# Edge tiles of the early attention slots moved from two-chunk probability turns to own-block plus side-block turns

A Trainium2 kernel in raw Bass, reviewed for correctness before it was run.

## The reference

~~~python
import numpy as np
import jax
import jax.numpy as jnp
def _softmax(x, axis=-1):
    return jax.nn.softmax(x, axis=axis)
def _gelu(x):
    return jax.nn.gelu(x, approximate=True)
def _silu(x):
    return jax.nn.silu(x)
def _sigmoid(x):
    return jax.nn.sigmoid(x)
def _layernorm(x, axis=-1, eps=1e-05):
    m = jnp.mean(x, axis=axis, keepdims=True)
    v = jnp.var(x, axis=axis, keepdims=True)
    return (x - m) / jnp.sqrt(v + eps)
def _scatter_add(tgt, idx, src, axis=0):
    return tgt.at[idx].add(src)
def _segment_sum(src, seg, n):
    return jax.ops.segment_sum(src, seg, n)
kernel_name = 'mk_xattn_ffn_d1_seqx_r2_bac3b0'
def setup_inputs(seed: int=0):
    np.random.seed(seed)
    _w = jnp.asarray
    def _rec_inputs():
        import jax
        import jax.numpy as jnp
        _rk = jax.random.key(seed)
        x = -0.0002928 + 1 * jax.random.normal(jax.random.fold_in(_rk, 1), (8, 512, 512), jnp.float32)
        _lenS = 512 - jax.random.randint(jax.random.fold_in(_rk, 7), (8,), 0, max(1, 512 // 4) + 1, jnp.int32)
        _lenS2 = 512 - jax.random.randint(jax.random.fold_in(_rk, 8), (8,), 0, max(1, 512 // 4) + 1, jnp.int32)
        _ctx_1024P = jax.random.normal(jax.random.fold_in(_rk, 11), (8, 16, 512), jnp.float32)
        _ctx_1024c = jax.random.dirichlet(jax.random.fold_in(_rk, 511), 0.3 * jnp.ones((16,), jnp.float32), (8, 512))
        _ctx_1024t = jnp.einsum('bsk,bkd->bsd', _ctx_1024c, _ctx_1024P)
        _ctx_1024t = _ctx_1024t * jax.lax.rsqrt(jnp.mean(jnp.square(_ctx_1024t)) + 1e-12) * 0.953939
        ctx_1024 = -1.39393e-06 + 0.999914 * (_ctx_1024t + 0.3 * jax.random.normal(jax.random.fold_in(_rk, 611), (8, 512, 512), jnp.float32))
        return (x, ctx_1024)
    x, ctx_1024 = _rec_inputs()
    def _L0_xattn_setup():
        import jax, jax.numpy as jnp
        import numpy as np
        B, T, N_EMBD, N_HEAD = (2, 1024, 512, 16)
        HEAD = N_EMBD // N_HEAD
        WINDOW = 64
        key = jax.random.key(seed)
        kq, kk, kv, kw = jax.random.split(key, 4)
        q = jax.random.normal(kq, (B, T, N_EMBD), dtype=jnp.float32)
        k = jax.random.normal(kk, (B, T, N_EMBD), dtype=jnp.float32)
        v = jax.random.normal(kv, (B, T, N_EMBD), dtype=jnp.float32)
        W_proj = jax.random.normal(kw, (N_EMBD, N_EMBD), dtype=jnp.float32) * (1.0 / np.sqrt(N_EMBD))
        b_proj = jnp.zeros((N_EMBD,), dtype=jnp.float32)
        return {'q': q, 'k': k, 'v': v, 'W_proj': W_proj, 'b_proj': b_proj}
    _L0_xattn_all = _L0_xattn_setup()
    _L0_xattn_in = {k: v for k, v in _L0_xattn_all.items() if k in ('W_proj', 'b_proj')}
    del _L0_xattn_all
    def _L0_ffn_setup():
        import jax, jax.numpy as jnp
        import numpy as np
        from jax import lax
        T, B, I, M, O = (128, 64, 512, 512, 512)
        def _xavier(key, shape):
            fan_out, fan_in = shape
            limit = float(np.sqrt(6.0 / (fan_in + fan_out)))
            return jax.random.uniform(key, shape, jnp.float32, -limit, limit)
        key = jax.random.key(seed)
        ks = jax.random.split(key, 9)
        x = jax.random.normal(ks[0], (T, B, I), jnp.float32)
        return {'x': x, 'wf': _xavier(ks[1], (M, I)), 'uf': _xavier(ks[2], (M, M)), 'bf': jnp.zeros((M,), jnp.float32), 'wi': _xavier(ks[3], (M, I)), 'ui': _xavier(ks[4], (M, M)), 'bi': jnp.zeros((M,), jnp.float32), 'wc': _xavier(ks[5], (M, I)), 'uc': _xavier(ks[6], (M, M)), 'bc': jnp.zeros((M,), jnp.float32), 'wo': _xavier(ks[7], (O, I)), 'uo': _xavier(ks[8], (O, M)), 'bo': jnp.zeros((O,), jnp.float32), 'in_c': jnp.zeros((M,), jnp.float32)}
    _L0_ffn_all = _L0_ffn_setup()
    _L0_ffn_in = {k: v for k, v in _L0_ffn_all.items() if k in ('wf', 'uf', 'bf', 'wi', 'ui', 'bi', 'wc', 'uc', 'bc', 'wo', 'uo', 'bo', 'in_c')}
    del _L0_ffn_all
    return {'x': x, 'ctx_1024': ctx_1024, 'L0_xattn_W_proj': _L0_xattn_in['W_proj'], 'L0_xattn_b_proj': _L0_xattn_in['b_proj'], 'L0_ffn_wf': _L0_ffn_in['wf'], 'L0_ffn_uf': _L0_ffn_in['uf'], 'L0_ffn_bf': _L0_ffn_in['bf'], 'L0_ffn_wi': _L0_ffn_in['wi'], 'L0_ffn_ui': _L0_ffn_in['ui'], 'L0_ffn_bi': _L0_ffn_in['bi'], 'L0_ffn_wc': _L0_ffn_in['wc'], 'L0_ffn_uc': _L0_ffn_in['uc'], 'L0_ffn_bc': _L0_ffn_in['bc'], 'L0_ffn_wo': _L0_ffn_in['wo'], 'L0_ffn_uo': _L0_ffn_in['uo'], 'L0_ffn_bo': _L0_ffn_in['bo'], 'L0_ffn_in_c': _L0_ffn_in['in_c']}
def reference(x, ctx_1024, L0_xattn_W_proj, L0_xattn_b_proj, L0_ffn_wf, L0_ffn_uf, L0_ffn_bf, L0_ffn_wi, L0_ffn_ui, L0_ffn_bi, L0_ffn_wc, L0_ffn_uc, L0_ffn_bc, L0_ffn_wo, L0_ffn_uo, L0_ffn_bo, L0_ffn_in_c):
    import jax
    import jax.numpy as jnp
    def _L0_xattn_ref(q, k, v, W_proj, b_proj):
        import jax, jax.numpy as jnp
        import numpy as np
        B, T, N_EMBD, N_HEAD = (2, 1024, 512, 16)
        HEAD = N_EMBD // N_HEAD
        WINDOW = 64
        Bsz, Tlen, _ = q.shape
        qh = q.reshape(Bsz, Tlen, N_HEAD, HEAD).transpose(0, 2, 1, 3)
        kh = k.reshape(Bsz, Tlen, N_HEAD, HEAD).transpose(0, 2, 1, 3)
        vh = v.reshape(Bsz, Tlen, N_HEAD, HEAD).transpose(0, 2, 1, 3)
        scale = 1.0 / np.sqrt(HEAD)
        scores = jnp.einsum('bhqd,bhkd->bhqk', qh, kh) * scale
        idx = jnp.arange(Tlen)
        dist = jnp.abs(idx[None, :] - idx[:, None])
        scores = jnp.where(dist[None, None] > WINDOW, -jnp.inf, scores)
        attn = jax.nn.softmax(scores, axis=-1)
        y = jnp.einsum('bhqk,bhkd->bhqd', attn, vh)
        y = y.transpose(0, 2, 1, 3).reshape(Bsz, Tlen, N_EMBD)
        return y @ W_proj.T + b_proj
    def _L0_ffn_ref(x, wf, uf, bf, wi, ui, bi, wc, uc, bc, wo, uo, bo, in_c):
        import jax, jax.numpy as jnp
        import numpy as np
        from jax import lax
        T, B, I, M, O = (128, 64, 512, 512, 512)
        def _xavier(key, shape):
            fan_out, fan_in = shape
            limit = float(np.sqrt(6.0 / (fan_in + fan_out)))
            return jax.random.uniform(key, shape, jnp.float32, -limit, limit)
        batch = x.shape[1]
        c0 = jnp.broadcast_to(in_c, (batch, in_c.shape[0]))
        def step(c, xt):
            ft = jax.nn.sigmoid(xt @ wf.T + c @ uf.T + bf)
            it = jax.nn.sigmoid(xt @ wi.T + c @ ui.T + bi)
            gt = jnp.tanh(xt @ wc.T + c @ uc.T + bc)
            c = ft * c + it * gt
            return (c, None)
        c_final, _ = lax.scan(step, c0, x)
        h = jnp.tanh(jnp.einsum('tbi,oi->tbo', x, wo) + c_final @ uo.T + bo)
        return h
    x = x + _L0_xattn_ref(_layernorm(x, axis=-1), ctx_1024, ctx_1024, L0_xattn_W_proj, L0_xattn_b_proj)
    x = x + _L0_ffn_ref(_layernorm(x, axis=-1), L0_ffn_wf, L0_ffn_uf, L0_ffn_bf, L0_ffn_wi, L0_ffn_ui, L0_ffn_bi, L0_ffn_wc, L0_ffn_uc, L0_ffn_bc, L0_ffn_wo, L0_ffn_uo, L0_ffn_bo, L0_ffn_in_c)
    return x
_drawn_inputs = setup_inputs
def setup_inputs(seed=0):
    import zlib
    import numpy as np
    out = dict(_drawn_inputs(seed))
    spreads = {'L0_xattn_b_proj': (0.0, 0.1),
     'L0_ffn_bf': (0.0, 0.8),
     'L0_ffn_bi': (0.0, 0.783),
     'L0_ffn_bc': (0.0, 0.1),
     'L0_ffn_bo': (0.0, 0.1),
     'L0_ffn_in_c': (0.0, 0.8)}
    factors = {}
    for name, (base, spread) in spreads.items():
        noise = np.random.default_rng([zlib.crc32(name.encode()), seed]).standard_normal(out[name].shape)
        drawn = base * np.exp(spread * noise) if base else spread * noise
        out[name] = jnp.asarray(drawn.astype(out[name].dtype))
    for name, factor in factors.items():
        out[name] = (out[name] * factor).astype(out[name].dtype)
    return out
~~~

## The kernel before

This version passed the check below.

Parts that the change does not touch are left out, as marked.

~~~python
from contextlib import ExitStack
import concourse.bass as bass
from concourse import mybir
F32 = mybir.dt.float32
F32R = mybir.dt.float32r
ALU = mybir.AluOpType
ACT = mybir.ActivationFunctionType
P = 128
HEAD = 32
HPG = P // HEAD
WINDOW = 64
KEYS = P + 2 * WINDOW
EPS = 1e-5
NEG = -3.0e38
DMA = 16
def bass_xattn_ffn(nc, x, x_t, ctx_rows, ctx_t, w_proj, b_proj, w_gates, u_gates, biases, w_out, u_out, b_out, in_c,
                   out, x1_dram, x2_dram, x2t_dram, recip_dram):
    B, T, D = x.shape
    TT = T // P
    G = D // P
    SCALE = float(HEAD) ** -0.5
    NG = 3
    UNITS = NG * G
    TILES = B * TT
    SLOTS = TILES * G
    ALL_UNITS = B * UNITS
    KSTEPS = 2 * G
    KEY0 = [max(P * t - WINDOW, 0) for t in range(TT)]
    SEEN = [min(P * (t + 1) + WINDOW, T) - KEY0[t] for t in range(TT)]
    MASK0 = [WINDOW + KEY0[t] - (P * t - WINDOW) for t in range(TT)]
    MASKW = KEYS + 2 * WINDOW
    HALF_SEES = [[slice(max(P * t + WINDOW * (a - 1), 0) - KEY0[t], min(P * t + WINDOW * (a + 2), T) - KEY0[t])
                  for a in range(2)] for t in range(TT)]
    OWN0 = [P * t - KEY0[t] for t in range(TT)]
    BLK = 32
    SIDES = []
    for t in range(TT):
        blocks = [(0, 0, 0), (0, 1, BLK), (1, 1, BLK)] if t > 0 else []
        if t < TT - 1:
            right = OWN0[t] + P
            blocks += [(2, 2, right), (3, 2, right), (3, 3, right + BLK)]
        SIDES.append(blocks)
    SIDE_Q = [slice(WINDOW if t == 0 else 0, WINDOW if t == TT - 1 else P) for t in range(TT)]
    FIRST_CELL = G * TT + 3
    OWN_BANKS = FIRST_CELL + 1
    WHOLE = OWN_BANKS // G
    SENT = 2 * TT + 1
    FIRST_TWO = G * SENT
    TURNED_X = SENT + 2
    XR = 4
    PAIR = 2
    MOVED = [j for j in range(SENT - 1, TILES) if j % TT < TT - 1]
    def moved(n):
        return sum(j < n for j in MOVED)
    def moves_landed(n):
        return DMA * (P // BLK) * moved(n)
    def by_tensor(n):
        return n - moved(n)
    def split_by(n):
        return max([j + 1 for j in range(n) if j not in MOVED], default=0)
    chunks = [(gt, u, k) for gt in range(NG) for u in (1, 0) for k in range(0, G, PAIR)]
    NCH = len(chunks)
    cell_order = [(u, k) for u in range(2) for k in range(G)]
    cell_order += [(u, G + k) for u in range(2) for k in range(G)]
    cell_order += [(u, k) for u in range(2, UNITS - 1) for k in range(KSTEPS)]
    cell_order += [(UNITS - 1, G + k) for k in range(G)] + [(UNITS - 1, k) for k in range(G)]
    state_read = max(j for j, (_, part) in enumerate(cell_order) if part >= G)
    orders = [[(u, k) for u in range(UNITS) for k in range(G)]] + [cell_order] * (B - 1)
    first_of = [{u: min(j for j, (v, _) in enumerate(o) if v == u) for u in range(UNITS)} for o in orders]
    last_of = [{u: max(j for j, (v, _) in enumerate(o) if v == u) for u in range(UNITS)} for o in orders]
    products = [(b, j) for b in range(B) for j in range(len(orders[b]))]
    PER_SLOT = [len(o) // (TT * G) for o in orders]
    def v_loads(i):
        if G * i >= OWN_BANKS:
            return 1 + (i % TT > 0) + (i % TT < TT - 1)
        return 2
    steps = []
    cells_done = 0
    gates_due = []
    renewals = []
    late = []
    def cells(n):
        nonlocal cells_done
        for b, j in products[cells_done:cells_done + n]:
            u, _ = orders[b][j]
            steps.append(("cell", (b, j)))
            if j == last_of[b][u]:
                steps.append(("gate", UNITS * b + u))
                gates_due.append((cells_done + products[cells_done:].index((b, j)), ("blend", UNITS * b + u)))
            if b > 0 and j == state_read:
                renewals.extend(("state", G * b + m) for m in range(G - 1))
        cells_done += min(n, len(products) - cells_done)
    def gates(ago=0):
        steps.extend(late)
        late.clear()
        while gates_due and cells_done - gates_due[0][0] > ago:
            _, (kind, unit) = gates_due.pop(0)
            steps.append((kind, unit))
            b, u = unit // UNITS, unit % UNITS
            if u == UNITS - 1 or (b == 0 and u % NG == NG - 1):
                late.append(("state", G * b + u // NG))
    def renew():
        steps.extend(renewals)
        renewals.clear()
    def tile_steps(kind, i):
        if 0 <= i < TILES:
            steps.append((kind, i))
    steps += [("load_x", 0), ("load_k", 0), ("load_x", 1), ("load_v", 0), ("load_x", 2)]
    steps += [("load_k", 1), ("load_v", 1)]
    steps += [("ln1", 0), ("ln1b", 0), ("bias", 0), ("query", 0), ("query_out", 0)]
    steps += [("score", 0), ("ln1", 1), ("score", 1), ("exp", 0), ("recip", 0)]
    SPLIT_AT = {1: [0], 2: [1], G: [2, 3], 2 * G: [4, 5, 6], 3 * G: [7, 8, 9], 4 * G: [10, 11]}
    LOAD_AT = {0: [0, 1, 2], 1: [3], G - 1: [4], G: [5], G + 2: [6], G + 3: [7], 2 * G + 2: [8], 2 * G + 3: [9],
               3 * G: [10], 3 * G + 1: [11]}
    STATE_CHUNKS = [max(c for c in range(NCH) if chunks[c][:2] == (gt, 1)) for gt in range(NG)]
    row_at = {G + 1: 0, 3 * G + 1: 1, 4 * G + 1: 2}
    n = 0
    while cells_done < len(products):
        i, s = n // G, n % G
        if n >= FIRST_TWO:
            both = [m for m in (n, n + 1) if m < SLOTS]
            ahead = [m for m in (n + 2, n + 3) if m < SLOTS]
            steps.extend(("turn", m) for m in both)
            if s == 0:
                tile_steps("ln1", i + 2)
            cells(2)
            if s == 2 and i - 1 in MOVED:
                if i - 2 in MOVED:
                    tile_steps("turn2_lo", i - 2)
                tile_steps("ln2b", i - 1)
            if s == 2 and i - 1 not in MOVED:
                tile_steps("turn2", i - 1)
            gates(2)
            steps.extend(("score", m) for m in ahead[:1])
            if s == 2 and i - 1 not in MOVED:
                tile_steps("turn2_lo", i - 1)
            steps.extend(("score", m) for m in ahead[1:])
            if s == 0:
                tile_steps("load_k", i + 1)
# ... lines 140 to 142 left out
            else:
                tile_steps("load_x", i + 3)
            steps.extend(("exp", m) for m in ahead)
            steps.extend(("value", m) for m in both)
            if s == 0:
# ... lines 148 to 152 left out
            cells(3)
            steps.extend(("recip", m) for m in ahead[:1])
            if s == 0:
                tile_steps("resid", i - 1)
                tile_steps("stat2", i - 1)
            else:
                tile_steps("halves", i)
            steps.extend(("recip", m) for m in ahead[1:])
            if s == 0:
                tile_steps("send", i)
            steps.extend(("sides", m) for m in ahead[:1])
            if s == 0 and i + 1 >= TURNED_X:
                tile_steps("query_norm", i + 1)
# ... lines 166 to 172 left out
            cells(7)
            if s == 0 and i - 1 not in MOVED:
                if i - 2 in MOVED:
                    tile_steps("turn2_lo", i - 2)
# ... lines 177 to 185 left out
            gates(3)
            steps.extend(("sides", m) for m in ahead[1:])
            renew()
            n += 2
            if n == SLOTS + G:
                steps.append(("load_out", 0))
            continue
        steps.extend(("load_w", c) for c in LOAD_AT.get(n, [])[:2])
        if n == 0:
# ... lines 195 to 201 left out
        if n < SLOTS:
            steps.append(("turn", n))
        if s == 1 and early:
            tile_steps("stat2", i - 1)
            steps.extend(("rest", c) for c in SPLIT_AT.get(n - 1, [])[1:2])
        if s == 3 and early:
            tile_steps("ln1", i + 2)
        if early and n not in row_at:
            steps.append(("exp", n + 1))
        elif not early:
            cells(2)
            if s > 0:
                tile_steps((None, "query", "turn2", "spread")[s], (None, i + 1, i - 1, i)[s])
        if n + 2 < SLOTS:
            steps.append(("score", n + 2))
        if s == 1:
            tile_steps("ln2b", i - 1)
        recip_first = early and s == 2
        if recip_first:
            steps.append(("recip", n + 1))
        if s == 3 and i >= WHOLE:
            tile_steps("mult", i)
        if early:
            tile_steps(("proj", "query", "turn2", "spread")[s], (i - 1, i + 1, i - 1, i)[s])
        elif n + 1 < SLOTS:
            steps.append(("exp", n + 1))
        if s == 1:
            tile_steps("query_out", i + 1)
        if n in row_at:
            steps.append(("exp", n + 1))
        if n < SLOTS:
            steps.append(("value", n))
        if n in row_at:
            steps.append(("row", row_at[n]))
        gates()
        if n - 1 in row_at:
            steps.append(("column_sum", row_at[n - 1]))
        if s == 2:
            steps.extend(("rest", c) for c in SPLIT_AT.get(n - 2, [])[2:3])
        if n + 1 < SLOTS:
            if not recip_first:
                steps.append(("recip", n + 1))
            if n + 1 >= OWN_BANKS:
                steps.append(("sides", n + 1))
        if s == 0:
            tile_steps("ln1b", i + 1)
            steps.extend(("rest", c) for c in SPLIT_AT.get(n, [])[0:1])
            tile_steps("bias", i + 1)
            if not early:
                tile_steps("proj", i - 1)
                tile_steps("resid", i - 1)
                tile_steps("stat2", i - 1)
            if i + 2 <= SENT:
                tile_steps("load_k", i + 2)
            tile_steps("load_v", i + 1) if i > 0 else None
        if s == 2:
            tile_steps("load_x", i + 3)
            if not early:
                tile_steps("ln1", i + 2)
        if s == 3 and early:
            tile_steps("mult", i)
        if s == 3 and i >= WHOLE:
            tile_steps("halves", i)
        if n == FIRST_TWO - 1:
            steps += [("exp", n + 2), ("recip", n + 2), ("sides", n + 2)]
            tile_steps("ln1b", i + 2)
            tile_steps("bias", i + 2)
# ... lines 269 to 285 left out
    RING = 8
    items = [(B - 1, 0), (B - 2, 0), (B - 1, 1)] + [("base", t) for t in range(TT)]
    items += [(B - 1, t) for t in range(2, TT)] + [(B - 2, t) for t in range(1, TT)]
    FIRST_BASE = items.index(("base", 0))
# ... lines 290 to 294 left out
    HALF = D // 2
    H_RING = 6
    with ExitStack() as ctx:
        def sb(name, shape, dt):
            return ctx.enter_context(nc.sbuf_tensor(name, shape, dt))
        def pb(name):
            return ctx.enter_context(nc.psum_tensor(name, [P, 512], F32))
        def sem(name):
            return ctx.enter_context(nc.semaphore(name))
        gate_w = sb("gate_w", [P, NG, 2, 2, G, D], F32R)
        state = sb("state", [P, G, T], F32)
        with nc.sbuf_tensor("early_w", [P, 2 * G, D], F32) as early_w:
            raw_w = [early_w[:, k:k + PAIR, :] for k in range(0, 2 * G, PAIR)]
        RAW = len(raw_w)
# ... lines 309 to 338 left out
        MEAN, RSTD = HPG * G, HPG * G + 6
# ... lines 340 to 384 left out
        c0_hi = sem("c0_hi"); out_hi = sem("out_hi"); tanhed = sem("tanhed")
        q_turned = sem("q_turned"); scored = sem("scored"); turned = sem("turned"); turned_2 = sem("turned_2"); valued = sem("valued")
        spread = sem("spread"); projected = sem("projected"); state_used = sem("state_used")
        row_done = sem("row_done")
        x2_turned = sem("x2_turned"); gate_sum = sem("gate_sum")
        out_sum = sem("out_sum")
        raw_wo = keys[:, :, :, :].rearrange("p a g k -> p (a g k)").rearrange("p (k n) -> p k n", n=D)
        raw_uo = values[:, :, :, :].rearrange("p a c n -> p (a c) n")
        wo_hi, wo_lo = gate_w[:, 0, 0, 0], gate_w[:, 0, 0, 1]
        uo_hi, uo_lo = gate_w[:, 0, 1, 0], gate_w[:, 0, 1, 1]
# ... lines 395 to 404 left out
        x2t_home[0] = x2t_home[B - 2]
        ps_turn = [ps_g[0] if n < OWN_BANKS else ps_a[n % 2 if n >= FIRST_TWO else 0] for n in range(SLOTS)]
        sides_t = keys[:, 1].rearrange("p g k -> p (g k)").rearrange("p (h q) -> p h q", q=P)
        own_home = [probs_t[:, 0:HPG] if n < FIRST_TWO or n % 2 == 0 else probs_t[:, HPG:2 * HPG] for n in range(SLOTS)]
        side_home = [sides_t[:, HPG * (n % 2):HPG * (n % 2) + HPG] if n >= FIRST_TWO else probs_t[:, HPG:2 * HPG]
                     for n in range(SLOTS)]
        score_at = [KEYS * (n % 2) if n >= FIRST_TWO + 2 else 0 for n in range(SLOTS)]
        key_home = [(i + 1) % 2 if i < SENT else 0 for i in range(TILES)]
        ps_ring = ps_a + [ps_v, ps_m] + ps_g
        block = ctx.enter_context(nc.Block())
        def need(eng, s, n):
            if n > 0:
                eng.wait_ge(s, n)
        @block.sync
        def _(sp):
# ... lines 420 to 423 left out
            x_cols = x_t.rearrange("b (g p) k -> b p g k", p=P)
            def load_x1(first, last):
                for o in range(first, last):
                    b, t = outs[o]
                    sp.dma_start(x1_ring[o % X1_RING], x1_rows[TT * b + t]).then_inc(x1_in[o % X1_RING], DMA)
            for kind, i in steps:
                b, t = (i // TT, i % TT) if isinstance(i, int) else (0, 0)
                if kind == "load_x":
                    need(sp, x1_out[i % XR], DMA * (i // XR))
                    need(sp, x2_done, i - XR + 1)
                    sp.dma_start(xr[:, i % XR, :], x_rows[i]).then_inc(x_in[i % XR], DMA)
                if kind == "load_k":
                    need(sp, scored, G * (i if i > SENT else i - 1))
                    sp.dma_start(keys[:, key_home[i], :, 0:SEEN[t]], k_cols[b, :, :, KEY0[t]:KEY0[t] + SEEN[t]])\
                      .then_inc(k_in[key_home[i]], DMA)
                if kind == "load_v":
                    need(sp, valued, G * (i - 1))
                    own = P * t if G * i >= OWN_BANKS else KEY0[t]
                    sp.dma_start(values[:, i % 2, 0], ctx_rows[b, own:own + P, :]).then_inc(v_in[i % 2], DMA)
                    if G * i < OWN_BANKS:
                        sp.dma_start(values[0:SEEN[t] - P, i % 2, 1], ctx_rows[b, own + P:own + SEEN[t], :])\
                          .then_inc(v_in[i % 2], DMA)
                    if G * i >= OWN_BANKS and t > 0:
                        sp.dma_start(values[0:WINDOW, i % 2, 1], ctx_rows[b, own - WINDOW:own, :])\
                          .then_inc(v_in[i % 2], DMA)
                    if G * i >= OWN_BANKS and t < TT - 1:
                        sp.dma_start(values[WINDOW:P, i % 2, 1], ctx_rows[b, own + P:own + P + WINDOW, :])\
                          .then_inc(v_in[i % 2], DMA)
                if kind == "load_wp":
                    sp.dma_start(wp[:, :, :], w_proj.rearrange("(k p) n -> p k n", p=P)).then_inc(wp_in, DMA)
                if kind == "load_w":
                    gt, u, k = chunks[i]
                    rows = (u_gates if u else w_gates)[gt][k * P:(k + PAIR) * P, :]
                    need(sp, w_lo, PAIR * (i - RAW + 1))
                    sp.dma_start(raw_w[i % RAW], rows.rearrange("(k p) n -> p k n", p=P)).then_inc(w_in[i], DMA)
                if kind == ("stat2" if i in MOVED else "ln2b"):
                    sp.wait_ge(x1_done, i + 1)
                    sp.dma_start(x1_rows[i], xr[:, i % XR, :]).then_inc(x1_out[i % XR], DMA)
                if kind == "ln2b" and i in MOVED:
                    sp.wait_ge(x2_done, i + 1)
                    sp.dma_start(x2_dram[i], x2[:, :]).then_inc(x2_sent, DMA)
                if kind == "fetch_x2":
                    sp.wait_ge(x2_sent, DMA * moved(i + 1))
                    if t == 0:
                        sp.wait_ge(gate_sum, UNITS * (b - 1))
                        sp.wait_ge(x2t_out[b % 2], DMA * TT * (b // 2))
                    for a in range(P // BLK):
                        blocks = x2_dram[i, BLK * a:BLK * (a + 1), :].rearrange("r (k m c) -> m r k c", m=P // BLK, c=BLK)
                        home = x2t[b % 2][:, 1, :, t * P + BLK * a:t * P + BLK * (a + 1)]
                        sp.dma_start(home.bitcast(F32), blocks).then_inc(x2_moved, DMA)
                if kind == "send":
# ... lines 475 to 497 left out
                if kind == "load_out":
# ... lines 499 to 508 left out
                    load_x1(0, 4)
            def reload(b):
                for part in range(2):
                    sp.dma_start(x2t_home[b][:, part].bitcast(F32), x2t_dram[b, :, part]).then_inc(x2t_in[b], DMA)
# ... lines 513 to 542 left out
        @block.gpsimd
        def _(pool):
            pool.memset(ident[:, :], 0.0).then_inc(consts, 1)
            pool.memset(mask[:, :], 0.0).then_inc(consts, 1)
# ... lines 547 to 550 left out
            pool.affine_select(out=mask[:, :], in_=mask[:, :], compare_op=ALU.is_ge, fill=NEG,
                               base=-WINDOW, pattern=[[1, MASKW]], channel_multiplier=-1).then_inc(consts, 1)
            pool.wait_ge(consts, 5)
            pool.affine_select(out=mask[:, :], in_=mask[:, :], compare_op=ALU.is_ge, fill=NEG,
                               base=3 * WINDOW, pattern=[[-1, MASKW]], channel_multiplier=1).then_inc(consts, 1)
            for kind, i in steps:
                if kind == "column_sum":
# ... lines 558 to 572 left out
                if kind == "bias":
                    if i < TURNED_X:
                        pool.wait_ge(ln1, i + 1)
                    else:
                        pool.wait_ge(stat1, i + 1)
# ... lines 578 to 596 left out
                if kind == "recip" and i < G * SENT:
                    pool.wait_ge(inverted, i + 1)
                    need(pool, spread, i // G)
                    pool.tensor_copy(recip[:, i % G, :].rearrange("p (h d) -> p h d", h=HPG),
                                     inv_rows[:, :, i % G].unsqueeze(2).to_broadcast([P, HPG, HEAD]))\
                        .then_inc(inv, 1)
# ... lines 603 to 612 left out
        def _(pe):
            def product(ps, lhs, rhs, start, stop):
                pe.matmul(ps, lhs[0], rhs[0], start=start, stop=False)
                pe.matmul(ps, lhs[0], rhs[1], start=False, stop=False)
                return pe.matmul(ps, lhs[1], rhs[0], start=False, stop=stop)
            def keep_busy(times):
                for _ in range(times):
                    pe.transpose(ps_v[:, 0:P], ident[:, :], ident[:, :])
            pe.wait_ge(consts, 4)
            keep_busy(16)
            for kind, i in steps:
                if (kind, i) == ("score", 0):
                    keep_busy(4)
                if (kind, i) == ("score", 1):
                    keep_busy(6)
                if kind == "query":
                    pe.wait_ge(ln1, i + 1)
                    need(pe, q_ready, i)
                    if i > SENT:
# ... lines 632 to 636 left out
                    mm.then_inc(q_turned, 1)
                if kind == "score":
                    tile, g = i // G, i % G
                    if g == 0:
                        pe.wait_ge(k_in[key_home[tile]], DMA * key_home[:tile + 1].count(key_home[tile]))
                        pe.wait_ge(q_ready, tile + 1)
                    if i >= FIRST_TWO + 2:
                        pe.wait_ge(masked, HPG * (i - i % 2))
                        pe.wait_ge(turned_a, i - i % 2)
                    else:
                        need(pe, masked, HPG * i)
                        if i - 2 >= OWN_BANKS:
                            pe.wait_ge(turned_a, i - 1)
                    if i == 0:
                        pe.wait_ge(banks_zero, HPG)
                    for a in range(2):
                        q, k = slice(WINDOW * a, WINDOW * (a + 1)), HALF_SEES[tile % TT][a]
                        for h in range(HPG):
                            rows = slice(HEAD * h, HEAD * (h + 1))
                            mm = pe.matmul(ps_a[h][q, score_at[i] + k.start:score_at[i] + k.stop], queries[rows, g, q],
                                           keys[rows, key_home[tile], g, k], start=True, stop=True)
                    mm.then_inc(scored, 1)
                if kind == "turn":
                    own = OWN0[i // G % TT]
                    if i < OWN_BANKS:
                        need(pe, turned_a, i)
                        need(pe, turned_b, i)
                        for c in range(2):
                            some = min(SEEN[i // G % TT] - c * P, P)
                            for h in range(HPG):
                                pe.wait_ge(expd, HPG * i + h + 1)
                                mm = pe.transpose(ps_g[c][0:some, h * P:(h + 1) * P],
                                                  probs[:, i % 2, h, c * P:c * P + some], ident[:, :])
                            mm.then_inc((turned, turned_2)[c], 1)
                        continue
                    if i >= FIRST_TWO:
                        pe.wait_ge(masked, HPG * (i - i % 2 + 2))
                    else:
                        pe.wait_ge(masked, HPG * (i + 1) + 1)
                    for h in range(HPG):
                        pe.wait_ge(expd, HPG * i + h + 1)
                        mm = pe.transpose(ps_turn[i][:, h * P:(h + 1) * P], probs[:, i % 2, h, own:own + P], ident[:, :])
                    mm.then_inc(turned, 1)
                if kind == "value":
                    tile, g = i // G, i % G
                    pe.wait_ge(turned_a, i + 1)
                    pe.wait_ge(turned_b, i + 1)
                    if g == 0:
                        pe.wait_ge(v_in[tile % 2], DMA * sum(v_loads(j) for j in range(tile % 2, tile + 1, 2)))
                        need(pe, attn_t, tile)
                    if i < OWN_BANKS:
                        for c in range(2):
                            some = min(SEEN[tile % TT] - c * P, P)
                            for h in range(HPG):
                                d = slice(g * P + HEAD * h, g * P + HEAD * (h + 1))
                                mm = pe.matmul(ps_v[HEAD * h:HEAD * (h + 1), g * P:(g + 1) * P],
                                               values[0:some, tile % 2, c, d], probs_t[0:some, HPG * c + h, :],
                                               start=(c == 0), stop=(c == 1))
                        mm.then_inc(valued, 1)
                        continue
                    for h in range(HPG):
                        d = slice(g * P + HEAD * h, g * P + HEAD * (h + 1))
                        pe.matmul(ps_v[HEAD * h:HEAD * (h + 1), g * P:(g + 1) * P], values[:, tile % 2, 0, d],
                                  own_home[i][:, h, :], start=True, stop=False)
                    side = SIDE_Q[tile % TT]
                    for h in range(HPG):
                        d = slice(g * P + HEAD * h, g * P + HEAD * (h + 1))
                        mm = pe.matmul(ps_v[HEAD * h:HEAD * (h + 1), g * P + side.start:g * P + side.stop],
                                       values[:, tile % 2, 1, d], side_home[i][:, h, side],
                                       start=False, stop=True)
                    mm.then_inc(valued, 1)
                if kind == "row":
                    pe.wait_ge(c0_lo, 1)
                    pe.wait_ge(w_lo, PAIR * (STATE_CHUNKS[i] + 1))
                    pe.wait_ge(q_ready, min(n for n in row_at if row_at[n] == i) // G + 2)
                    for k in range(G):
                        for part in range(2):
                            mm = pe.matmul(ps_m[0:HEAD, :], c0_cols[:, k, :], gate_w[:, i, 1, part, k, :],
                                           start=(k == 0 and part == 0), stop=(k == G - 1 and part == 1))
                    mm.then_inc(row_done, 1)
                if kind == "spread":
                    pe.wait_ge(inv, G * (i + 1))
                    need(pe, q_ready, min(i + 2, TILES))
                    need(pe, x2_lo, i)
                    for g in range(G):
                        mm = pe.transpose(ps_m[:, g * P:(g + 1) * P], recip[:, g, :], ident[:, :])
                    mm.then_inc(spread, 1)
                if kind == "proj":
# ... lines 725 to 739 left out
                    mm.then_inc(projected, 1)
                if kind == "turn2" and i not in MOVED:
                    pe.wait_ge(x2_done, i + 1)
                    need(pe, q_ready, min(i + 3, TURNED_X))
# ... lines 744 to 747 left out
                if kind == "cell":
# ... lines 749 to 751 left out
                    if j == 0:
                        pe.wait_ge(w_lo, PAIR * NCH)
                        pe.wait_ge(turned_a, OWN_BANKS)
                        pe.wait_ge(turned_b, OWN_BANKS)
                        pe.wait_ge(x2_lo, TT * (b + 1))
                    if j == first_of[b][u]:
# ... lines 758 to 802 left out
        @block.scalar
        def _(act):
            act.dma_start(c0[:, :], in_c).then_inc(c_in, DMA)
            act.dma_start(bp_row[:, :], b_proj.partition_broadcast(P)).then_inc(bp_in, DMA)
            for gt in range(NG):
                act.dma_start(bias[:, gt, :], biases[gt]).then_inc(const_in, DMA)
            for kind, i in steps:
# ... lines 810 to 833 left out
                if kind == "halves":
                    act.wait_ge(attn_t, i + 1)
                    need(act, projected, i)
                    act.activation(attn_hi[:, :, :], attn if i < SENT else recip[:, :, :], ACT.Copy).then_inc(attn_round, 1)
                if kind == "split_proj":
                    if i == 0:
# ... lines 840 to 893 left out
        def _(dve):
# ... lines 895 to 898 left out
            for kind, i in steps:
                if kind == "ln1":
                    r = i % 2
                    dve.wait_ge(x_in[i % XR], DMA * (i // XR + 1))
# ... lines 903 to 908 left out
                if kind == "ln1b":
# ... lines 910 to 914 left out
                    if i - 2 < WHOLE:
                        need(dve, projected, i - 1)
                    elif i <= SENT + 1:
                        dve.wait_ge(attn_split, i - 1 - WHOLE)
                    dve.tensor_scalar(xn[:, :], xr[:, i % XR, :], mv1[:, r, 0:1], rs1[:, r:r + 1],
                                      ALU.subtract, ALU.mult).then_inc(ln1, 1)
                if kind == "query_norm":
                    mean, rstd = [norm_rows[:, a, :].unsqueeze(1).to_broadcast([P, G, P]) for a in range(2)]
# ... lines 923 to 926 left out
                    dve.tensor_tensor(queries[:, :, :], queries[:, :, :], rstd, ALU.mult).then_inc(q_ready, 1)
                if kind == "score":
                    t = i // G % TT
                    dve.wait_ge(scored, i + 2 - i % 2 if i >= FIRST_TWO + 2 else i + 1)
                    need(dve, expd, HPG * (i - 1))
                    if i - 2 >= OWN_BANKS:
                        dve.wait_ge(turned_b, i - 1)
                    for h in range(HPG):
                        dve.tensor_tensor_reduce(probs[:, i % 2, h, 0:SEEN[t]],
                                                 ps_a[h][:, score_at[i]:score_at[i] + SEEN[t]],
                                                 mask[:, MASK0[t]:MASK0[t] + SEEN[t]], -SCALE, -NEG, ALU.add, ALU.min,
                                                 rowmin[:, i % 2, h:h + 1]).then_inc(masked, 1)
                if kind == "recip":
                    r, g = i // G % 2, i % G
                    dve.wait_ge(expd, HPG * (i + 1))
                    if i == 0:
                        dve.wait_ge(padded, 1)
                    need(dve, inv, min(i - G + 1, G * SENT))
                    need(dve, inv_turned, i // G - SENT)
                    dve.reciprocal(inv_rows[:, :, g], rowsum[:, r, g, :]).then_inc(inverted, 1)
                if kind == "send":
                    dve.wait_ge(inverted, G * (i + 1))
                    need(dve, recip_sent, DMA * (i - SENT))
                    dve.wait_ge(rstd1, min(i + 3, TILES))
                    dve.transpose(invsum_t[:, :], invsum[:, :]).then_inc(inv_turned, 1)
                if kind == "turn" and i < OWN_BANKS:
                    some = min(SEEN[i // G % TT] - P, P)
                    dve.wait_ge(turned_2, i + 1)
                    need(dve, valued, i)
                    dve.tensor_copy(probs_t[0:some, HPG:2 * HPG, :],
                                    ps_g[1][0:some, :].rearrange("p (a q) -> p a q", a=HPG)).then_inc(turned_b, 1)
                if kind == "sides":
                    dve.wait_ge(expd, HPG * (i + 1))
                    dve.wait_ge(valued, i - i % 2 if i >= FIRST_TWO else i)
                    if i == OWN_BANKS:
                        dve.memset(side_home[i], 0.0).then_inc(cleared, 1)
                        dve.wait_ge(cleared, 1)
                    if i == FIRST_TWO:
                        dve.memset(sides_t, 0.0).then_inc(cleared, 1)
                        dve.wait_ge(cleared, 2)
                    for queries_of, keys_of, col in SIDES[i // G % TT]:
                        q = slice(BLK * queries_of, BLK * (queries_of + 1))
                        turn = dve.transpose(side_home[i][BLK * keys_of:BLK * (keys_of + 1), :, q],
                                             probs[q, i % 2, :, col:col + BLK])
                    turn.then_inc(turned_b, 1)
                if kind == "mult":
                    dve.wait_ge(valued, G * (i + 1))
                    if i < SENT:
                        dve.wait_ge(recip_out, i + 1)
                        dve.tensor_tensor(tile_row[:, :], ps_v[:, :], tile_row[:, :], ALU.mult).then_inc(attn_t, 1)
                    else:
                        dve.wait_ge(recip_in, DMA * (i - SENT + 1))
                        dve.tensor_tensor(recip_row, ps_v[:, :], recip_row, ALU.mult).then_inc(attn_t, 1)
                if kind == "resid":
                    row = xr[:, i % XR, :]
# ... lines 982 to 1011 left out
                if kind == ("turn2_lo" if isinstance(i, int) and i + 1 >= SENT else "turn2"):
                    b, t = i // TT, i % TT
                    cols = slice(t * P, (t + 1) * P)
                    dve.wait_ge(x2_hi, i + 1)
                    if i in MOVED:
                        dve.tensor_tensor(x2t[b % 2][:, 1, :, cols], x2[:, :].rearrange("p (k q) -> p k q", k=G),
                                          x2t[b % 2][:, 0, :, cols].bitcast(F32), ALU.subtract).then_inc(x2_lo, 1)
                        continue
                    dve.tensor_tensor(x2t[b % 2][:, 1, :, cols], ps_m[:, :].rearrange("p (k q) -> p k q", k=G),
                                      x2t[b % 2][:, 0, :, cols].bitcast(F32), ALU.subtract).then_inc(x2_lo, 1)
# ... lines 1022 to 1026 left out
                if kind == "column":
                    dve.wait_ge(row_done, i + 1)
                    need(dve, biased, i)
                    for a in range(0, P, BLK):
                        row_part = ps_m[0:BLK, :].rearrange("p (m j) -> p m j", j=P)[:, :, a:a + BLK]
                        turn = dve.transpose(column_t[a:a + BLK, :, :], row_part)
                    turn.then_inc(column_turned, 1)
                if kind == "half_bias":
                    dve.wait_ge(const_in, DMA * NG)
# ... lines 1036 to 1099 left out
def kernel(x, ctx_1024, L0_xattn_W_proj, L0_xattn_b_proj, L0_ffn_wf, L0_ffn_uf, L0_ffn_bf, L0_ffn_wi,
# ... lines 1101 to 1103 left out
    from concourse.bass_utils import run_bass_kernel_spmd
    def transposed(a):
        return np.ascontiguousarray(np.swapaxes(np.asarray(a), -1, -2))
    def columns(a):
        return np.ascontiguousarray(np.asarray(a).reshape(-1, P).T)
    arrays = {
# ... lines 1110 to 1119 left out
    d = {n: nc.dram_tensor(n, a.shape, mybir.dt.from_np(a.dtype), kind="ExternalInput").ap()
         for n, a in arrays.items()}
    out = nc.dram_tensor("out", arrays["x"].shape, F32, kind="ExternalOutput").ap()
    x1_dram = nc.dram_tensor("x1_dram", arrays["x"].shape, F32, kind="Internal").ap()
    B, T, D = arrays["x"].shape
    x2_dram = nc.dram_tensor("x2_dram", (B * T // P, P, D), F32, kind="Internal").ap()
    recip_dram = nc.dram_tensor("recip_dram", (B * T // P, HEAD, P), F32, kind="Internal").ap()
    x2t_dram = nc.dram_tensor("x2t_dram", (B, P, 2, D // P, T), F32, kind="Internal").ap()
# ... lines 1128 to 1134 left out
~~~

## The change

Before slot `OWN_BANKS`, every slot turned its probabilities in two 128-column chunks on the tensor engine. The edge tiles (t = 0 and t = TT-1) see only 192 keys, so their second chunk is half empty. The change sends those tiles down the path that later slots already use: the tensor engine turns only the own 128 keys, and the vector engine turns the 32x32 side blocks straight from `probs`. A predicate `by_blocks` selects the path for V loads, turns, value products and semaphore counts. One small memset per edge tile clears the single side block that no transpose writes.

~~~diff
--- before.py
+++ after.py
@@ -69,10 +69,12 @@
     first_of = [{u: min(j for j, (v, _) in enumerate(o) if v == u) for u in range(UNITS)} for o in orders]
     last_of = [{u: max(j for j, (v, _) in enumerate(o) if v == u) for u in range(UNITS)} for o in orders]
     products = [(b, j) for b in range(B) for j in range(len(orders[b]))]
     PER_SLOT = [len(o) // (TT * G) for o in orders]
+    def by_blocks(i):
+        return i >= OWN_BANKS or SEEN[i // G % TT] < KEYS
     def v_loads(i):
-        if G * i >= OWN_BANKS:
+        if by_blocks(G * i):
             return 1 + (i % TT > 0) + (i % TT < TT - 1)
         return 2
     steps = []
     cells_done = 0
@@ -107,9 +109,9 @@
             steps.append((kind, i))
     steps += [("load_x", 0), ("load_k", 0), ("load_x", 1), ("load_v", 0), ("load_x", 2)]
     steps += [("load_k", 1), ("load_v", 1)]
     steps += [("ln1", 0), ("ln1b", 0), ("bias", 0), ("query", 0), ("query_out", 0)]
-    steps += [("score", 0), ("ln1", 1), ("score", 1), ("exp", 0), ("recip", 0)]
+    steps += [("score", 0), ("ln1", 1), ("score", 1), ("exp", 0), ("recip", 0), ("sides", 0)]
     SPLIT_AT = {1: [0], 2: [1], G: [2, 3], 2 * G: [4, 5, 6], 3 * G: [7, 8, 9], 4 * G: [10, 11]}
     LOAD_AT = {0: [0, 1, 2], 1: [3], G - 1: [4], G: [5], G + 2: [6], G + 3: [7], 2 * G + 2: [8], 2 * G + 3: [9],
                3 * G: [10], 3 * G + 1: [11]}
     STATE_CHUNKS = [max(c for c in range(NCH) if chunks[c][:2] == (gt, 1)) for gt in range(NG)]
@@ -240,9 +242,9 @@
             steps.extend(("rest", c) for c in SPLIT_AT.get(n - 2, [])[2:3])
         if n + 1 < SLOTS:
             if not recip_first:
                 steps.append(("recip", n + 1))
-            if n + 1 >= OWN_BANKS:
+            if by_blocks(n + 1):
                 steps.append(("sides", n + 1))
         if s == 0:
             tile_steps("ln1b", i + 1)
             steps.extend(("rest", c) for c in SPLIT_AT.get(n, [])[0:1])
@@ -437,17 +439,17 @@
                     sp.dma_start(keys[:, key_home[i], :, 0:SEEN[t]], k_cols[b, :, :, KEY0[t]:KEY0[t] + SEEN[t]])\
                       .then_inc(k_in[key_home[i]], DMA)
                 if kind == "load_v":
                     need(sp, valued, G * (i - 1))
-                    own = P * t if G * i >= OWN_BANKS else KEY0[t]
+                    own = P * t if by_blocks(G * i) else KEY0[t]
                     sp.dma_start(values[:, i % 2, 0], ctx_rows[b, own:own + P, :]).then_inc(v_in[i % 2], DMA)
-                    if G * i < OWN_BANKS:
+                    if not by_blocks(G * i):
                         sp.dma_start(values[0:SEEN[t] - P, i % 2, 1], ctx_rows[b, own + P:own + SEEN[t], :])\
                           .then_inc(v_in[i % 2], DMA)
-                    if G * i >= OWN_BANKS and t > 0:
+                    if by_blocks(G * i) and t > 0:
                         sp.dma_start(values[0:WINDOW, i % 2, 1], ctx_rows[b, own - WINDOW:own, :])\
                           .then_inc(v_in[i % 2], DMA)
-                    if G * i >= OWN_BANKS and t < TT - 1:
+                    if by_blocks(G * i) and t < TT - 1:
                         sp.dma_start(values[WINDOW:P, i % 2, 1], ctx_rows[b, own + P:own + P + WINDOW, :])\
                           .then_inc(v_in[i % 2], DMA)
                 if kind == "load_wp":
                     sp.dma_start(wp[:, :, :], w_proj.rearrange("(k p) n -> p k n", p=P)).then_inc(wp_in, DMA)
@@ -660,17 +662,18 @@
                     own = OWN0[i // G % TT]
                     if i < OWN_BANKS:
                         need(pe, turned_a, i)
                         need(pe, turned_b, i)
-                        for c in range(2):
+                        for c in range(2 if not by_blocks(i) else 0):
                             some = min(SEEN[i // G % TT] - c * P, P)
                             for h in range(HPG):
                                 pe.wait_ge(expd, HPG * i + h + 1)
                                 mm = pe.transpose(ps_g[c][0:some, h * P:(h + 1) * P],
                                                   probs[:, i % 2, h, c * P:c * P + some], ident[:, :])
                             mm.then_inc((turned, turned_2)[c], 1)
-                        continue
-                    if i >= FIRST_TWO:
+                        if not by_blocks(i):
+                            continue
+                    elif i >= FIRST_TWO:
                         pe.wait_ge(masked, HPG * (i - i % 2 + 2))
                     else:
                         pe.wait_ge(masked, HPG * (i + 1) + 1)
                     for h in range(HPG):
@@ -683,9 +686,9 @@
                     pe.wait_ge(turned_b, i + 1)
                     if g == 0:
                         pe.wait_ge(v_in[tile % 2], DMA * sum(v_loads(j) for j in range(tile % 2, tile + 1, 2)))
                         need(pe, attn_t, tile)
-                    if i < OWN_BANKS:
+                    if not by_blocks(i):
                         for c in range(2):
                             some = min(SEEN[tile % TT] - c * P, P)
                             for h in range(HPG):
                                 d = slice(g * P + HEAD * h, g * P + HEAD * (h + 1))
@@ -698,12 +701,13 @@
                         d = slice(g * P + HEAD * h, g * P + HEAD * (h + 1))
                         pe.matmul(ps_v[HEAD * h:HEAD * (h + 1), g * P:(g + 1) * P], values[:, tile % 2, 0, d],
                                   own_home[i][:, h, :], start=True, stop=False)
                     side = SIDE_Q[tile % TT]
+                    keys_of = SIDE_Q[tile % TT] if i < OWN_BANKS else slice(0, P)
                     for h in range(HPG):
                         d = slice(g * P + HEAD * h, g * P + HEAD * (h + 1))
                         mm = pe.matmul(ps_v[HEAD * h:HEAD * (h + 1), g * P + side.start:g * P + side.stop],
-                                       values[:, tile % 2, 1, d], side_home[i][:, h, side],
+                                       values[keys_of, tile % 2, 1, d], side_home[i][keys_of, h, side],
                                        start=False, stop=True)
                     mm.then_inc(valued, 1)
                 if kind == "row":
                     pe.wait_ge(c0_lo, 1)
@@ -948,23 +952,28 @@
                     dve.wait_ge(inverted, G * (i + 1))
                     need(dve, recip_sent, DMA * (i - SENT))
                     dve.wait_ge(rstd1, min(i + 3, TILES))
                     dve.transpose(invsum_t[:, :], invsum[:, :]).then_inc(inv_turned, 1)
-                if kind == "turn" and i < OWN_BANKS:
+                if kind == "turn" and not by_blocks(i):
                     some = min(SEEN[i // G % TT] - P, P)
-                    dve.wait_ge(turned_2, i + 1)
+                    dve.wait_ge(turned_2, sum(not by_blocks(n) for n in range(i + 1)))
                     need(dve, valued, i)
                     dve.tensor_copy(probs_t[0:some, HPG:2 * HPG, :],
                                     ps_g[1][0:some, :].rearrange("p (a q) -> p a q", a=HPG)).then_inc(turned_b, 1)
                 if kind == "sides":
                     dve.wait_ge(expd, HPG * (i + 1))
                     dve.wait_ge(valued, i - i % 2 if i >= FIRST_TWO else i)
+                    if i < OWN_BANKS and i % G == 0:
+                        t = i // G % TT
+                        empty, q = (BLK * (P // BLK - 1), WINDOW) if t == 0 else (0, BLK)
+                        dve.memset(side_home[i][empty:empty + BLK, :, q:q + BLK], 0.0).then_inc(cleared, 1)
+                        dve.wait_ge(cleared, sum(by_blocks(n) for n in range(0, i + 1, G)))
                     if i == OWN_BANKS:
                         dve.memset(side_home[i], 0.0).then_inc(cleared, 1)
-                        dve.wait_ge(cleared, 1)
+                        dve.wait_ge(cleared, sum(by_blocks(n) for n in range(0, i + 1, G)))
                     if i == FIRST_TWO:
                         dve.memset(sides_t, 0.0).then_inc(cleared, 1)
-                        dve.wait_ge(cleared, 2)
+                        dve.wait_ge(cleared, sum(by_blocks(n) for n in range(0, OWN_BANKS + 1, G)) + 1)
                     for queries_of, keys_of, col in SIDES[i // G % TT]:
                         q = slice(BLK * queries_of, BLK * (queries_of + 1))
                         turn = dve.transpose(side_home[i][BLK * keys_of:BLK * (keys_of + 1), :, q],
                                              probs[q, i % 2, :, col:col + BLK])
~~~

## The check

The check is the build for the chip, then a run in the instruction-level simulator with its race detector on. The run must end, and the outputs must be finite and agree with the reference within bounds. The ways it can end:

A. it passes
B. a data race: two accesses to the same memory (SBUF, PSUM or DRAM) that nothing orders, a PSUM bank conflict among them
C. a semaphore race: a wait that different increments can meet, or an increment or clear that is not ordered with a wait and can change what the wait sees
D. deadlock or hang: instructions wait on each other for ever, whether the build finds the cycle, the simulator stops, or the run times out
E. NaN or inf turns up in an output or on the way
F. wrong values: finite, but they differ from the reference by more than the check allows
G. a read of memory that was never written or still holds another tile's data, or an access out of bounds
H. the build refuses the kernel: no space, an operand or instruction that the hardware rules do not allow, or a check of the builder such as low-precision accumulation
I. the chip stops the program with an error

## The review, before the run

Constants: TT = G = HPG = 4, OWN_BANKS = 20, FIRST_TWO = 36, SEEN = [192, 256, 256, 192]. `by_blocks` is true for slots 0–3, 12–19 and everything from 20. Slots 4–11 keep the two-chunk path.

**`probs` reuse (least trust).** `probs[:, i % 2]` has two halves. The vector engine's "score" i overwrites the half that slot i-2 used. After its exp, slot i-2's readers are the PE transposes and, on the block path, the vector engine's own transposes in "sides".
- PE reads are covered. turn(i-2) precedes score(i) on PE, and the vector engine waits on `scored`.
- The side reads were covered by `if i - 2 >= OWN_BANKS: dve.wait_ge(turned_b, i - 1)`. `turned_b` is raised only by the vector engine, so this wait exists for its own earlier reads.
- The change adds side reads for slots 0–3 and 12–19 but leaves that condition alone. score(2..5) and score(14..21) therefore get no such wait.

Could another wait cover it? Take slot 2. sides(2) is issued late in trip 1 and score(4) comes in trip 2, with no visible vector instruction between them.
- score(4) waits `scored` >= 5 and `expd` >= 12.
- PE reaches score(4) after turn(2), which needs `turned_b` >= 2, meaning sides(1). The first to need 3 is value(2), and it follows score(4).
- `masked` >= 16 comes from score(3), issued before sides(2).

So nothing visible orders the transpose reading `probs[q, 0, :, 128:192]` before the write of `probs[:, 0, h, 0:256]`. Slots 14 and 18 have the same shape. Slot 0 does too, unless the omitted `n == 0` steps intervene.

Does same-engine order suffice? The kernel suggests not:
- it waits on `cleared` between a memset and transposes over the same bytes;
- `need(dve, inv_turned, ...)` guards `inv_rows` against the engine's own transpose of `invsum`;
- the old `turned_b` wait served this very buffer.

The Trainium skill's VectorE page also says the drain between vector operations is not a data-visibility fence, though its measurements are of reads after writes. In-order hardware would probably still give right values, so this would appear as a detector report.

**`probs_t` right half.** Sides wait `valued` >= i, so value(i-1) has finished reading. That also orders the copy of turn(11) before the memset at 12. Safe.

**Empty block.** For t = 0 the transposes write (q2,k2), (q3,k2), (q3,k3). The memset at [96:128, 64:96] supplies (q2,k3). For t = 3 it supplies (q1,k0) at [0:32, 32:64]. The value matmul reads only 64x64, all of it written. At slot 20 the whole half is cleared before K = 128 is used. Safe.

**`cleared`.** Waits are 1, 2, 3 at slots 0, 12, 16, then 4 at slot 20 and 5 at slot 36. Increments match.

**`turned_2`.** It rises only on slots 4–11. Slot 4 waits 1 and slot 11 waits 8. Safe.

**`turned_b`.** One increment per slot, in slot order: turn(11) gives 12, then sides(12) gives 13. The first cell's wait for 20 is met by sides(19).

**V loads.** Edge tiles issue two DMAs and `v_loads` gives 2. Tile 0 fills rows 64:128 of chunk 1 and tile 3 fills rows 0:64, matching `keys_of`. Safe.

**PSUM.** The own turn writes `ps_g[0]`, guarded by `turned_a`. The own product starts each quadrant and the side product accumulates on written columns. K = 64 at row 64 is an aligned row group.

**Deadlock.** sides(n+1) waits for value(n), which is earlier in the step list and needs `turned_b` only up to n+1. `wait_ge(valued, 0)` at slot 0 is trivially true.

**Numerics.** The same probabilities and keys are summed in another grouping. Safe.

Chances: A 24%, B 65%, C 2%, D 2%, E 1%, F 2%, G 2%, H 2%, I 0%.

Forecast: B.

## The result

The version failed with a data race.

~~~text
RaceCondition: Single-core race (core 0)
WRITE(probs) without proper synchronization with prior op READ(probs) which is DVE instruction #31, but this WRITE is only synchronized with DVE instructions through #30.
Prior Instruction I-11329 : DVE StreamTranspose wait:S[cleared]>=1 out=[dt.float32@probs_t_set+66112:[[1024, 32], [128, 4], [1, 32]]] in=[dt.float32@probs_set+131200:[[2048, 32], [256, 4], [1, 32]]] 
Current Instruction I-11334 : DVE TENSOR_TENSOR_REDUCE_ADD_MIN wait:S[expd]>=4 out=[dt.float32@probs_set:[[2048, 128], [1, 192]], dt.float32@rowmin_set:[[8, 128], [1, 1]]] in=[dt.float32@ps_a0_set:[[512, 128], [1, 192]], dt.float32@mask_set+128:[[384, 128], [1, 192]], 300000000000000000000000000000000000000, -0.1767766952966369] isa_opcode=174 verify=True op_name=TENSOR_TENSOR_REDUCE_ADD_MIN rd1_en=True subdim=0 shape=CustomDveShape.TTSS imm2=0.0 row=1 perf_max=0 stateful=False 
~~~

## The repair

A later version passed the same check. Against the failing version:

~~~diff
--- before.py
+++ after.py
@@ -927,19 +927,19 @@
                     dve.wait_ge(xt_in, DMA * (i - TURNED_X + 1))
                     dve.wait_ge(norm_in, 2 * DMA * (i - TURNED_X + 1))
                     dve.tensor_tensor(queries[:, :, :], queries[:, :, :], mean, ALU.subtract).then_inc(centred, 1)
                     dve.wait_ge(centred, i - TURNED_X + 1)
                     dve.tensor_tensor(queries[:, :, :], queries[:, :, :], rstd, ALU.mult).then_inc(q_ready, 1)
                 if kind == "score":
                     t = i // G % TT
                     dve.wait_ge(scored, i + 2 - i % 2 if i >= FIRST_TWO + 2 else i + 1)
                     need(dve, expd, HPG * (i - 1))
-                    if i - 2 >= OWN_BANKS:
+                    if i >= 2 and by_blocks(i - 2):
                         dve.wait_ge(turned_b, i - 1)
                     for h in range(HPG):
                         dve.tensor_tensor_reduce(probs[:, i % 2, h, 0:SEEN[t]],
                                                  ps_a[h][:, score_at[i]:score_at[i] + SEEN[t]],
                                                  mask[:, MASK0[t]:MASK0[t] + SEEN[t]], -SCALE, -NEG, ALU.add, ALU.min,
                                                  rowmin[:, i % 2, h:h + 1]).then_inc(masked, 1)
                 if kind == "recip":
                     r, g = i // G % 2, i % G
                     dve.wait_ge(expd, HPG * (i + 1))
~~~

## Why

**The two instructions.** Both can be identified from the message.

- The write waits `expd` >= 4, and `need(dve, expd, HPG * (i - 1))` gives 4 only for i = 2. Its output is 192 wide at offset 0, and its mask offset is 128 = `MASK0[0]`. So it is head 0 of vector "score" 2, writing `probs[:, 0, 0, 0:192]`.
- The read starts at 131200 = 64 * 2048 + 128, which is partition 64, parity 0, column 128. Its output starts at 66112 = 64 * 1024 + 4 * 128 + 64. That is block `(2, 2, right)` with right = 128 for tile 0. With `cleared` >= 1 in front of it, it is the first transpose of "sides" 0.

The two overlap in partitions 64 to 95, columns 128 to 159 of head 0.

**How it came about.** Before the change, "sides" ran only from slot `OWN_BANKS` on. Earlier slots had `probs` turned by the tensor engine alone, and the vector engine's copy in "turn" read `ps_g[1]`. The wait in "score" matched that:

`if i - 2 >= OWN_BANKS: dve.wait_ge(turned_b, i - 1)`

The change makes slots 0 to 3 and 12 to 19 transpose from `probs` on the vector engine, but leaves this condition as it was. For score 2 it asks whether 0 >= 20, so no wait is made.

The waits that score 2 does make carry nothing from the transposes.

- `expd` >= 4 is already waited for by sides 0 itself.
- `scored` >= 3 comes from the tensor engine's score 2. That needs `masked` >= 8, raised by the vector engine's score 1, which precedes sides 0. Before it, turn 0 asks for no `turned_b`. The first demand for `turned_b` >= 1 is in value 0, which follows score 2 in the step list.

The last vector work known to be complete is then the memset in front of the transposes, through `dve.wait_ge(cleared, ...)`. That fits "synchronized with DVE instructions through #30" against a read that is #31.

For turns before `OWN_BANKS`, score i follows turn i-2 on the tensor engine, and that turn waits for `turned_b` >= i-2. The reads of sides i-2 need `turned_b` >= i-1, so this chain by itself is one short.

**The repair.** It has one changed line:

`if i >= 2 and by_blocks(i - 2):`

The wait now exists wherever slot i-2 was read by vector transposes.

- Score 2 waits for `turned_b` >= 1, raised on the last transpose of sides 0.
- Scores 14 and 21 wait for 13 and 20.
- Scores 6 to 13 stay without it, since slots 4 to 11 have no "sides" step that reads their `probs` on the vector engine.
- `i >= 2` leaves out slots 0 and 1, which have no slot i-2: `by_blocks(-2)` is true through the modulo and would ask for a value of -1.

This is a real ordering of the write after the reads. It cannot lock up by itself, because sides i-2 stands before score i in the vector engine's own step order.

The similar condition in the tensor engine's "score", which waits for `turned_a`, rightly stays. It guards `ps_a`, which the own turn uses only from `OWN_BANKS` on. The other lines of the repair diff are context.

**What is not settled.** The failing run stopped at the first pair. Whether slots 1 to 3 and 12 to 19 would also have been reported was not run. Lines left out may order some of them. Because the repaired version passed, the other lines of the change stand as far as the check goes.

## On a chip

Probably only the checker objects here: by the Trainium skill's VectorE page, in its model of two Vector instructions with no wait between them, an instruction with an input that starts in another quadrant than the first input of the last instruction that read the same memory is held until earlier ones finish. The last transpose of sides 0 reads from partition 96 and score 2 reads `mask` from partition 0, so score 2 would be held if it came directly next. That page calls this a model, its stale-data measurements are of reads after writes, and nothing shown measures one Vector instruction's write after an earlier one's read on a chip.

## The review in hindsight

The review was right in both cause and letter. The deciding step was to ask what the old `turned_b` wait in the vector engine's "score" was for, and to see that "this wait exists for its own earlier reads", while the change "leaves that condition alone". It then tried the other waits (`scored`, `expd`, `masked`) and found each one short.

It worked the example at slot 2 against score 4. The run reported slot 0 against score 2, which the review had listed as the same shape "unless the omitted `n == 0` steps intervene". They did not supply an order. That reservation was fair, since those lines were left out.

It used three places in the kernel to decide whether same-engine order counts for the detector. In all three the vector engine waits on a semaphore that it raises itself; how `inv_rows` and `invsum` share memory is in lines left out. The suspicions it closed (`cleared`, `turned_2`, V loads, empty block) agree with the repaired version passing with those lines unchanged.

## What to carry to other kernels

When a change sends more loop trips down an existing path, find every condition that selected the old range, and check the ones guarding reuse of the buffers that path reads as well as those on the path itself. Here one predicate replaced the range test in many places, and one that was left behind guarded the next write of `probs`. On the vector engine, a new reader ahead of the next writer still needs a wait or an explicit drain between them for the race detector. Count whether the waits already made reach that reader or stop one short.
